# A change to a kernel

A Trainium2 kernel in raw Bass for eight cores. Each change is traced through the code before it is run; then its result is given, and at the end why.

## The reference

~~~python
import numpy as np
import jax
import jax.numpy as jnp
def _softmax(x, axis=-1):
    return jax.nn.softmax(x, axis=axis)
def _gelu(x):
    return jax.nn.gelu(x, approximate=True)
def _silu(x):
    return jax.nn.silu(x)
def _sigmoid(x):
    return jax.nn.sigmoid(x)
def _layernorm(x, axis=-1, eps=1e-5):
    m = jnp.mean(x, axis=axis, keepdims=True)
    v = jnp.var(x, axis=axis, keepdims=True)
    return (x - m) / jnp.sqrt(v + eps)
def _scatter_add(tgt, idx, src, axis=0):
    return tgt.at[idx].add(src)
def _segment_sum(src, seg, n):
    return jax.ops.segment_sum(src, seg, n)
kernel_name = 'mk_sandwich_d1_jaxref_1024_98165c'
def setup_inputs(seed: int = 0):
    np.random.seed(seed)
    _w = jnp.asarray
    def _L0_attn_setup():
        import jax, jax.numpy as jnp
        import numpy as np
        DIM = 1024
        STATE_DIM = 256
        SEL_HIDDEN = 512
        BATCH = 4
        SEQ = 4096
        key = jax.random.key(seed)
        ks = jax.random.split(key, 6)
        x = jax.random.normal(ks[0], (BATCH, SEQ, DIM), dtype=jnp.float32)
        W_in = jax.random.normal(ks[1], (STATE_DIM, DIM), dtype=jnp.float32) / np.sqrt(DIM)
        W_sel_in = jax.random.normal(ks[2], (SEL_HIDDEN, DIM), dtype=jnp.float32) / np.sqrt(DIM)
        W_sel_out = jax.random.normal(ks[3], (4 * STATE_DIM, SEL_HIDDEN), dtype=jnp.float32) / np.sqrt(SEL_HIDDEN)
        W_out = jax.random.normal(ks[4], (DIM, STATE_DIM), dtype=jnp.float32) / np.sqrt(STATE_DIM)
        d_param = jnp.ones((STATE_DIM,), dtype=jnp.float32)
        return {'x': x, 'W_in': W_in, 'W_sel_in': W_sel_in, 'W_sel_out': W_sel_out, 'W_out': W_out, 'd_param': d_param}
    _L0_attn_in = _L0_attn_setup()
    def _L0_ffn_setup():
        import jax, jax.numpy as jnp
        import numpy as np
        B, S, D_MODEL, D_HIDDEN = (4, 2048, 1024, 4096)
        def act_quant(x):
            scale = 127.0 / jnp.clip(jnp.max(jnp.abs(x), axis=-1, keepdims=True), 1e-05)
            return jnp.clip(jnp.round(x * scale), -128, 127) / scale
        def weight_quant(w):
            scale = 1.0 / jnp.clip(jnp.mean(jnp.abs(w)), 1e-05)
            return jnp.clip(jnp.round(w * scale), -1, 1) / scale
        def bit_linear(x, w):
            xq = x + jax.lax.stop_gradient(act_quant(x) - x)
            wq = w + jax.lax.stop_gradient(weight_quant(w) - w)
            return jnp.einsum('bsd,hd->bsh', xq, wq)
        def depthwise_conv1d(x_bcl, w, b):
            y = jax.lax.conv_general_dilated(x_bcl, w, window_strides=(1,), padding=[(1, 1)], dimension_numbers=('NCH', 'OIH', 'NCH'), feature_group_count=x_bcl.shape[1])
            return y + b[None, :, None]
        key = jax.random.key(seed)
        ks = jax.random.split(key, 5)
        lim1 = 1.0 / np.sqrt(D_MODEL)
        lim2 = 1.0 / np.sqrt(D_HIDDEN)
        limc = 1.0 / np.sqrt(3.0)
        return {'x': jax.random.normal(ks[0], (B, S, D_MODEL), dtype=jnp.float32), 'w1': jax.random.uniform(ks[1], (D_HIDDEN, D_MODEL), jnp.float32, -lim1, lim1), 'conv_w': jax.random.uniform(ks[2], (D_HIDDEN, 1, 3), jnp.float32, -limc, limc), 'conv_b': jax.random.uniform(ks[3], (D_HIDDEN,), jnp.float32, -limc, limc), 'w2': jax.random.uniform(ks[4], (D_MODEL, D_HIDDEN), jnp.float32, -lim2, lim2)}
    _L0_ffn_in = _L0_ffn_setup()
    _d = {
        "L0_attn_x": _L0_attn_in["x"],
        "L0_attn_W_in": _L0_attn_in["W_in"],
        "L0_attn_W_sel_in": _L0_attn_in["W_sel_in"],
        "L0_attn_W_sel_out": _L0_attn_in["W_sel_out"],
        "L0_attn_W_out": _L0_attn_in["W_out"],
        "L0_attn_d_param": _L0_attn_in["d_param"],
        "L0_ffn_w1": _L0_ffn_in["w1"],
        "L0_ffn_conv_w": _L0_ffn_in["conv_w"],
        "L0_ffn_conv_b": _L0_ffn_in["conv_b"],
        "L0_ffn_w2": _L0_ffn_in["w2"],
    }
    _x0 = _d["L0_attn_x"]
    _d["L0_attn_x"] = jax.random.normal(jax.random.fold_in(jax.random.key(seed), 1), (8, 4096, 1024), dtype=_x0.dtype)
    del _x0
    return _d
def reference(L0_attn_x, L0_attn_W_in, L0_attn_W_sel_in, L0_attn_W_sel_out, L0_attn_W_out, L0_attn_d_param, L0_ffn_w1, L0_ffn_conv_w, L0_ffn_conv_b, L0_ffn_w2):
    def _L0_attn_ref(x, W_in, W_sel_in, W_sel_out, W_out, d_param):
        import jax, jax.numpy as jnp
        import numpy as np
        DIM = 1024
        STATE_DIM = 256
        SEL_HIDDEN = 512
        BATCH = 4
        SEQ = 4096
        u = jnp.einsum('btd,nd->btn', x, W_in)
        sel_h = jax.nn.silu(jnp.einsum('btd,hd->bth', x, W_sel_in))
        gates = jnp.einsum('bth,gh->btg', sel_h, W_sel_out)
        a_raw, b_raw, c_raw, d_raw = jnp.split(gates, 4, axis=-1)
        a = jax.nn.sigmoid(a_raw)
        b = jnp.tanh(b_raw)
        c = jnp.tanh(c_raw)
        dg = jax.nn.sigmoid(d_raw)
        bu = b * u
        aT = jnp.swapaxes(a, 0, 1)
        buT = jnp.swapaxes(bu, 0, 1)
        h0 = jnp.zeros((x.shape[0], W_in.shape[0]), dtype=x.dtype)
        def step(h_prev, ab):
            a_t, bu_t = ab
            h_t = a_t * h_prev + bu_t
            return (h_t, h_t)
        _, hT = jax.lax.scan(step, h0, (aT, buT))
        h = jnp.swapaxes(hT, 0, 1)
        y = c * h + d_param[None, None, :] * dg * u
        return jnp.einsum('btn,dn->btd', y, W_out)
    def _L0_ffn_ref(x, w1, conv_w, conv_b, w2):
        import jax, jax.numpy as jnp
        import numpy as np
        B, S, D_MODEL, D_HIDDEN = (4, 2048, 1024, 4096)
        def act_quant(x):
            scale = 127.0 / jnp.clip(jnp.max(jnp.abs(x), axis=-1, keepdims=True), 1e-05)
            return jnp.clip(jnp.round(x * scale), -128, 127) / scale
        def weight_quant(w):
            scale = 1.0 / jnp.clip(jnp.mean(jnp.abs(w)), 1e-05)
            return jnp.clip(jnp.round(w * scale), -1, 1) / scale
        def bit_linear(x, w):
            xq = x + jax.lax.stop_gradient(act_quant(x) - x)
            wq = w + jax.lax.stop_gradient(weight_quant(w) - w)
            return jnp.einsum('bsd,hd->bsh', xq, wq)
        def depthwise_conv1d(x_bcl, w, b):
            y = jax.lax.conv_general_dilated(x_bcl, w, window_strides=(1,), padding=[(1, 1)], dimension_numbers=('NCH', 'OIH', 'NCH'), feature_group_count=x_bcl.shape[1])
            return y + b[None, :, None]
        h = bit_linear(x, w1)
        h = depthwise_conv1d(h.transpose(0, 2, 1), conv_w, conv_b)
        h = h.transpose(0, 2, 1)
        h = jax.nn.silu(h)
        return bit_linear(h, w2)
    x = L0_attn_x
    x = x + _layernorm(_L0_attn_ref(_layernorm(x, axis=-1), L0_attn_W_in, L0_attn_W_sel_in, L0_attn_W_sel_out, L0_attn_W_out, L0_attn_d_param), axis=-1)
    x = x + _layernorm(_L0_ffn_ref(_layernorm(x, axis=-1), L0_ffn_w1, L0_ffn_conv_w, L0_ffn_conv_b, L0_ffn_w2), axis=-1)
    return x
~~~

## The kernel

This version passes the check below. Parts that the changes do not touch are left out, as marked.

~~~python
import numpy as np
import concourse.bass as bass
import concourse.mybir as mybir
from contextlib import ExitStack
from concourse.bass_utils import run_bass_kernel_spmd
from concourse.alu_op_type import AluOpType as OP
F32 = mybir.dt.float32
BF16 = mybir.dt.bfloat16
F8 = mybir.dt.float8e4
AF = mybir.ActivationFunctionType
AX = mybir.AxisListType.X
D = 1024
T_TOK = 4096
HD = 4096
# ... lines 15 to 17 left out
RC = 12582912.0
NG = 32
NB = 16
NF = 8
NXS = 11
NH4 = 72
LAG = 6
class Q:
# ... lines 26 to 37 left out
    def wait(self, en, *toks):
        for s, v in self.fresh(en, toks):
            self.q[en].append(lambda e, S, s=s, v=v: e.wait_ge(S[s], v))
    def op(self, en, f, *toks, inc=True, attach=True):
        need = self.fresh(en, toks)
        on = need.pop() if need and attach and en != "t" else None
        for s, v in need:
            self.q[en].append(lambda e, S, s=s, v=v: e.wait_ge(S[s], v))
        sem = self.OWN[en] if inc else None
        if inc:
            self.cnt[sem] = self.cnt.get(sem, 0) + 1
# ... lines 49 to 54 left out
        self.q[en].append(emit)
        return (sem, self.cnt[sem]) if inc else None
    def dma(self, en, out, in_, sem, *toks):
        self.wait(en, *toks, (sem, self.cnt.get(sem, 0)))
        self.cnt[sem] = self.cnt.get(sem, 0) + 16
        self.q[en].append(lambda e, S: e.dma_start(out=out, in_=in_).then_inc(S[sem], 16))
        return (sem, self.cnt[sem])
    def all(self):
        return list(self.cnt.items())
def build_program():
# ... lines 65 to 70 left out
    w1T_h = nc.dram_tensor("w1T", [128, 8 * HD], F32, kind="ExternalInput").ap()
    w2T_h = nc.dram_tensor("w2T", [128, 32 * D], F32, kind="ExternalInput").ap()
    dp_h = nc.dram_tensor("dp", [128, 2], F32, kind="ExternalInput").ap()
    cw_h = nc.dram_tensor("cw", [128, 96], F32, kind="ExternalInput").ap()
# ... lines 75 to 81 left out
    def sb(name, cols, dt):
        at = place[0]
        place[0] = at + (cols * size[dt] + 31) // 32 * 32
        return nc.alloc_sbuf_tensor_at(name, [128, cols], dt, offset=at)
    w1q = sb("w1q", 8 * HD, F8)
    w2q_at = place[0]
    w2q = sb("w2q", 32 * D, F8)
    identf = sb("identf", 128, F32)
    identb = sb("identb", 128, BF16)
    ones = sb("ones", 128, F32)
    dp2 = sb("dp2", 2, F32)
    cwt = sb("cwt", 96, F32)
# ... lines 94 to 104 stand in the diff
    wsoT = sb("wsoT_b", 4 * D, BF16)
    woutT = sb("woutT_b", 2 * D, BF16)
    xinT = [sb("xinT%d" % k, 8 * 256, BF16) for k in range(2)]
    place[0] = both_end + 32 * 1024
    kw = [sb("kw%d" % k, D, F32) for k in range(2)]
    stgC = [sb("stgC%d" % k, D, F32) for k in range(4)]
# ... lines 111 to 113 left out
    selh = sb("selh", 4 * 256, BF16)
    u_sb = [sb("u_sb%d" % k, 512, BF16) for k in range(2)]
    ad = sb("ad", 1024, F32)
    bcg = sb("bcg", 1024, BF16)
    bu = sb("bu", 512, F32)
# ... lines 119 to 125 stand in the diff
    place[0] = w2q_at
    stg = [sb("stg%d" % k, D, F32) for k in range(8)]
    assert place[0] <= w2q_at + 32 * D
    place[0] = both_end
    h4 = sb("h4", NH4 * 512, BF16)
    xqT = [xqT0, sb("xqT1", 4096, BF16)]
# ... lines 132 to 136 left out
    amax = sb("amax", 512, BF16)
    bc2 = [sb("bc2_%d" % k, 512, BF16) for k in range(2)]
    x2q = [sb("x2q%d" % k, D, F32) for k in range(2)]
    kqB = sb("kqB", D, F32)
    xqmB = sb("xqmB", D, BF16)
# ... lines 142 to 149 stand in the diff
    assert max(a_end, b_end) <= nc.sbuf_usable_end, (a_end, b_end, nc.sbuf_usable_end)
    ps = lambda name, cols: st_.enter_context(nc.psum_tensor(name, [128, cols], F32))
    with st_:
        pF = ps("pF", 2048)
        pO = ps("pO", 1024)
        pT0 = ps("pT0", 512)
        pT1 = ps("pT1", 512)
        pT0b = pT0.ap().bitcast(BF16).rearrange("p (k t) -> p k t", k=8)
        pT1b = pT1.ap().bitcast(BF16).rearrange("p (k t) -> p k t", k=8)
# ... lines 159 to 161 left out
        rcc = consts[:, 0:1]
        nrc = consts[:, 3:4]
        one1 = ones[:, 0:1]
# ... lines 165 to 172 left out
        V = lambda f, *t, **kw_: q.op("v", f, *t, **kw_)
        A = lambda f, *t, **kw_: q.op("a", f, *t, **kw_)
        G = lambda f, *t, **kw_: q.op("g", f, *t, **kw_)
        P = lambda f, *t, **kw_: q.op("t", f, *t, **kw_)
        G(lambda e: e.memset(consts[:, 0:1], RC))
        G(lambda e: e.memset(consts[:, 1:2], -0.5))
        g_nrc = G(lambda e: e.memset(consts[:, 3:4], -RC))
        t = G(lambda e: e.memset(ones[:, :], 1.0))
        G(lambda e: e.memset(nmean[:, 0:1], 0.0))
        g_nm0 = G(lambda e: e.memset(nmean[:, NG + 1:NG + 2], 0.0))
        g_idf = G(lambda e: e.affine_select(
# ... lines 184 to 189 stand in the diff
        d_wso = q.dma("g", wsoT[:, :], wsoT_h[:, :], "wa2")
        d_small = [q.dma("sy", dp2[:, :], dp_h[:, :], "sm0"),
                   q.dma("sy", cwt[:, :], cw_h[:, :], "sm1"),
                   q.dma("sy", cbt[:, :], cb_h[:, :], "sm2")]
        v_dp2 = V(lambda e: e.tensor_scalar_mul(dp2[:, :], dp2[:, :], 0.5), d_small[0])
        Z = lambda n=NG + 2: [None] * n
        x_ld, v_st1, g_nm, g_r1, g_c, a_xn, p_t1, v_t1 = (Z(), Z(), Z(), Z(), Z(), Z(), Z(),
                                                                Z())
        p_u, p_sel, a_u, a_selh, p_bc, p_ad, a_bc, a_ad = (Z(), Z(), Z(), Z(), Z(), Z(), Z(), Z())
        v_bu, v_du, v_ch, v_y = Z(), Z(), Z(), Z()
        p_o, v_st2, g_r2, v_x2, d_x2 = Z(), Z(), Z(), Z(), Z()
        v_mx, a_sq, g_r3, v_a1, a_k, v_xq, p_t2, a_t2 = Z(), Z(), Z(), Z(), Z(), Z(), Z(), Z()
        pT1_free = [None]
        a_junk = [None]
        def slot(gi):
            return xs[gi % NXS]
        def load_x(gi):
            if gi >= NG:
                return
            old = gi - NXS
            x_ld[gi] = q.dma("sy", slot(gi)[:, 0:D], x_h[128 * gi:128 * (gi + 1), :],
                             "xl%d" % (gi % NXS),
                             *((a_k[old], d_x2[old], v_mx[old], a_sq[old]) if old >= 0 else ()))
        def cols(name, k, n):
            for j in range(n):
                sc(name, n * k + j)
            at = col[(name, n * k)]
            return sm[:, at:at + n]
        def ln1_stats(gi):
            X, k = slot(gi), gi % 2
            both = cols("bn1", k, 12)
            old = v_st1[gi - 2] if gi >= 2 else None
            V(lambda e: e.bn_stats(both[:, 0:6], X[:, 0:512]), x_ld[gi], old)
            t = V(lambda e: e.bn_stats(both[:, 6:12], X[:, 512:1024]))
            v_st1[gi] = V(lambda e: e.bn_aggr(X[:, D:D + 2], both), t)
        def ln1_chain(gi):
            X, r1, ee, nm = slot(gi), sc("r1", gi % 2), sc("e1", gi % 2), nmean[:, gi + 1:gi + 2]
            t = G(lambda e: e.tensor_scalar(ee, X[:, D + 1:D + 2], EPS, None, OP.add), v_st1[gi])
            g_nm[gi] = G(lambda e: e.tensor_scalar(nm, X[:, D:D + 1], -1.0, None, OP.mult))
            g_r1[gi] = G(lambda e: e.tensor_tensor(r1, ee, nhalf, OP.pow), t)
        def ln1_center(gi):
            X, nm = slot(gi), nmean[:, gi + 1:gi + 2]
            g_c[gi] = G(lambda e: e.tensor_scalar(X[:, 0:D], X[:, 0:D], nm, one1, OP.add, OP.mult), g_nm[gi])
        def ln1_xn(gi):
            a_xn[gi] = A(lambda e: e.activation(
                xn[gi % 2][:, :], slot(gi)[:, 0:D], AF.Identity, scale=sc("r1", gi % 2)),
                p_t1[gi - 2] if gi >= 2 else None, g_r1[gi], g_c[gi])
        def ln1_T(gi):
            q.wait("t", v_idb, a_xn[gi], v_t1[gi - 1] if gi else None)
            for k in range(8):
                p_t1[gi] = P(lambda e, k=k: e.transpose(
                    pT0b[:, k, :], xn[gi % 2][:, 128 * k:128 * (k + 1)], identb[:, :]),
                    inc=(k == 7))
        def ln1_Tev(gi):
            b, s = gi // 2, gi % 2
            dst = xinT[b % 2].ap().rearrange("p (k t) -> p k t", k=8)[:, :, 128 * s:128 * (s + 1)]
            v_t1[gi] = V(lambda e: e.tensor_copy(dst, pT0b[:, :, :]),
# ... lines 247 to 257 stand in the diff
            q.wait("t", d_wsel, a_bc[b - 1] if b else None)
            for m in range(4):
                for k in range(8):
                    p_sel[b] = P(lambda e, m=m, k=k: e.matmul(
                        pF[:, 256 * m:256 * (m + 1)],
                        wselT[:, 512 * k + 128 * m:512 * k + 128 * (m + 1)],
# ... lines 264 to 271 stand in the diff
        def gates_mm(b):
            def quad(at, order):
                for gi_, m in enumerate(order):
                    for k in range(4):
                        t = P(lambda e, gi_=gi_, m=m, k=k: e.matmul(
                            pF[:, at + 256 * gi_:at + 256 * (gi_ + 1)],
                            wsoT[:, 1024 * k + 128 * m:1024 * k + 128 * (m + 1)],
                            selh[:, 256 * k:256 * (k + 1)], start=(k == 0), stop=(k == 3)),
                            inc=(gi_ == 3 and k == 3))
# ... lines 281 to 287 stand in the diff
                        v_ch[b - 1] if b else None, p_bc[b])
        def ad_ev(b):
            a_ad[b] = A(lambda e: e.activation(ad[:, :], pF[:, 1024:2048], AF.Tanh, scale=0.5),
                        v_y[b - 1] if b else None, p_ad[b])
        def recur(b):
            par = b % 2
            u, h, ho, y = u_sb[par], hsc[par], hsc[1 - par], ysb[par]
            t_a = V(lambda e: e.tensor_scalar(ad[:, 0:512], ad[:, 0:512], 0.5, 0.5, OP.mult, OP.add),
                    a_ad[b], v_y[b - 1] if b else None)
            v_bu[b] = V(lambda e: e.tensor_tensor(bu[:, :], bcg[:, 0:512], u[:, :], OP.mult),
                        a_bc[b], a_u[b])
            v_du[b] = V(lambda e: e.scalar_tensor_tensor(
                ad[:, 512:1024], ad[:, 512:1024], 1.0, u[:, :], OP.add, OP.mult), a_u[b])
            for n in range(2):
                init = 0.0 if b == 0 else ho[:, 256 * n + 255:256 * n + 256]
                t = V(lambda e, n=n, init=init: e.tensor_tensor_scan(
                    h[:, 256 * n:256 * (n + 1)], ad[:, 256 * n:256 * (n + 1)],
                    bu[:, 256 * n:256 * (n + 1)], init, OP.mult, OP.add), t_a, v_bu[b])
            v_ch[b] = V(lambda e: e.tensor_tensor(ch[:, :], bcg[:, 512:1024], h[:, :], OP.mult), t)
            for n in range(2):
                v_y[b] = V(lambda e, n=n: e.scalar_tensor_tensor(
                    y[:, 256 * n:256 * (n + 1)], ad[:, 512 + 256 * n:512 + 256 * (n + 1)],
                    dp2[:, n:n + 1], ch[:, 256 * n:256 * (n + 1)], OP.mult, OP.add),
                    v_dp2, p_o[2 * b - 3] if b >= 2 else None, v_ch[b], v_du[b])
        def out_mm(gi):
            b, s = gi // 2, gi % 2
            y = ysb[b % 2]
            q.wait("t", a_wout, v_y[b], v_x2[gi - 1] if gi else None)
            for n in range(2):
                for jj in range(2):
                    p_o[gi] = P(lambda e, n=n, jj=jj: e.matmul(
# ... lines 319 to 321 left out
                        start=(n == 0), stop=(n == 1)), inc=(n == 1 and jj == 1))
# ... lines 323 to 328 left out
        def out_chain(gi):
            mv, r2, ee = cols("m2", gi % 2, 2), sc("r2", gi % 2), sc("e2", gi % 2)
            t = G(lambda e: e.tensor_scalar(ee, mv[:, 1:2], EPS, None, OP.add), v_st2[gi])
            g_r2[gi] = G(lambda e: e.tensor_tensor(r2, ee, nhalf, OP.pow), t)
        def out_res(gi):
            X = slot(gi)
            v_x2[gi] = V(lambda e: e.scalar_tensor_tensor(
                X[:, 0:D], pO[:, :], sc("r2", gi % 2), X[:, 0:D], OP.mult, OP.add),
                g_r2[gi], a_xn[gi])
# ... lines 338 to 341 left out
        def ln3_max(gi, src):
            v_mx[gi] = V(lambda e: e.tensor_reduce(sc("mx", gi % 2), src[:, 0:D], AX, OP.max,
                                                   apply_absolute_value=True),
                         v_x2[gi], xq_ld[gi])
        def ln3_sq(gi, src, jk):
            a_junk[0] = a_sq[gi] = A(lambda e: e.activation(
                jk[:, :], src[:, 0:D], AF.Square, accum_out=sc("ssq", gi % 2)),
                a_junk[0], v_x2[gi], xq_ld[gi], attach=False)
        def ln3_chain(gi):
            k = gi % 2
            e3, r3, ssq = sc("e3", k), sc("r3", k), sc("ssq", k)
            t = G(lambda e: e.tensor_scalar(e3, ssq, 1.0 / D, EPS, OP.mult, OP.add), a_sq[gi])
            g_r3[gi] = G(lambda e: e.tensor_tensor(r3, e3, nhalf, OP.pow), t)
        def ln3_fin(gi):
            k = gi % 2
            mx, r3, mab, inv, a1, g1 = [sc(n, k) for n in ("mx", "r3", "mab", "inv", "a1", "g1")]
            t = V(lambda e: e.tensor_scalar(mab, mx, r3, 1e-5, OP.mult, OP.max),
                  v_mx[gi], g_r3[gi])
            t2 = V(lambda e: e.reciprocal(inv, mab), t)
            V(lambda e: e.tensor_scalar(g1, mab, 1.0 / 127.0, None, OP.mult))
            v_a1[gi] = V(lambda e: e.tensor_scalar(a1, r3, inv, 127.0, OP.mult, OP.mult), t2)
        def quant_k(gi, src, kq):
            a_k[gi] = A(lambda e: e.activation(kq[:, :], src[:, 0:D], AF.Identity,
                                               bias=rcc, scale=sc("a1", gi % 2)),
                        v_xq[gi - 1] if gi else None, v_a1[gi])
        def quant_x(gi, kq, xqm):
            v_xq[gi] = V(lambda e: e.tensor_scalar(xqm[:, :], kq[:, :], -RC, sc("g1", gi % 2),
                                                   OP.add, OP.mult),
                         p_t2[gi - 1] if gi else None, a_k[gi])
        def quant_T(gi, xqm):
            q.wait("t", v_xq[gi], pT1_free[0])
            for c in range(8):
                p_t2[gi] = P(lambda e, c=c: e.transpose(
                    pT1b[:, c, :], xqm[:, 128 * c:128 * (c + 1)], identb[:, :]),
                    inc=(c == 7))
        def quant_Tev(gi, dst, *toks):
            pT1_free[0] = a_t2[gi] = A(lambda e: e.activation(
                dst.rearrange("p (k t) -> p k t", k=8), pT1b[:, :, :], AF.Identity),
# ... lines 380 to 388 stand in the diff
            while n_issued[0] < min(upto, len(order)):
                k = n_issued[0]
                h, p = order[k]
# ... lines 392 to 415 stand in the diff
                                                   apply_absolute_value=True), *toks)
            a_junk[0] = A(lambda e: e.activation(junk[:, :], S_[:, :], AF.Abs, accum_out=c),
# ... lines 418 to 446 stand in the diff
            c = sc("wom", n)
            t = V(lambda e, n=n, c=c: e.reduce_sum(c, wo_f[n][:, :], AX), d_wo)
            t = V(lambda e, c=c: e.tensor_scalar(c, c, -1.0 / D, None, OP.mult), t)
            a_wout = A(lambda e, n=n, c=c: e.activation(
                woutT[:, D * n:D * (n + 1)], wo_f[n][:, :], AF.Identity, bias=c), t)
        q.wait("a", g_nrc, a_wout)
        work = weight_work()
# ... lines 454 to 456 left out
        grp = lambda n: n if 0 <= n < NG else None
        for H in range(NG + 7):
            gT, go, gs, gk, gq = (grp(H - d) for d in (1, 6, 7, 8, 9))
            gs, gk, gq = (g if g is not None and g < 4 else None for g in (gs, gk, gq))
            bu_ = (H - 3) // 2 if H % 2 == 1 and 0 <= (H - 3) // 2 < NB else None
            bg = (H - 4) // 2 if H % 2 == 0 and 0 <= (H - 4) // 2 < NB else None
            br = (H - 5) // 2 if H % 2 == 1 and 0 <= (H - 5) // 2 < NB else None
            load_x(H + 2)
            if grp(H - 7) is not None:
                store_x2(H - 7)
            if gs is not None:
                ln3_sq(gs, slot(gs), junk)
                ln3_max(gs, slot(gs))
            if go is not None:
                out_mm(go)
            if gT is not None:
                ln1_T(gT)
            if H < NG:
                ln1_stats(H)
                ln1_chain(H)
            if go is not None:
                out_stats(go)
                out_chain(go)
            if H < NG:
                ln1_center(H)
            if gT is not None:
                ln1_Tev(gT)
            if gq is not None:
                quant_T(gq, xqmA)
# ... lines 486 to 492 stand in the diff
            if bg is not None:
                gates_mm(bg)
                bc_ev(bg)
            if gq is not None:
                quant_Tev(gq, xqT0[:, D * gq:D * (gq + 1)])
            if H < NG:
                ln1_xn(H)
# ... lines 500 to 506 stand in the diff
                out_res(go)
            if H < 8:
                next(work, None)
            if bu_ is not None:
# ... lines 511 to 520 stand in the diff
        g_re, g_sv = Z(NW // 4), Z(NW // 4)
        v_q, p_w2 = Z(NW), Z(NW)
        v_bc2, v_amax, v_g2 = Z(NF + 1), Z(NF + 1), Z(NF + 1)
        x2_ld, d_out = Z(NG + 2), Z(NG + 2)
# ... lines 525 to 539 stand in the diff
        def load_x2q(gi):
            if gi < NG:
                xq_ld[gi] = q.dma("sy", x2q[gi % 2][:, :], x2_h[128 * gi:128 * (gi + 1), :],
                                  "xq%d" % (gi % 2), a_k[gi - 2])
        def w1_mm(n):
            f, c = n // 32, n % 32
            xT = xqT[f % 2].ap().rearrange("p (g k t) -> p g k t", g=4, k=8)
            q.wait("t", a_t2[4 * f + 3], a_ev[n - 2] if n >= 2 else None)
            for k in range(8):
                p_w1[n] = P(lambda e, k=k: e.matmul(
                    bankW1[n % 2], w1q[:, HD * k + 128 * c:HD * k + 128 * (c + 1)],
                    xT[:, :, k, :], start=(k == 0), stop=(k == 7)),
                    inc=(k == 7))
        def evac(n):
            a_ev[n] = A(lambda e: e.activation(hp3[:, n % 8, 2:514], bankW1[n % 2], AF.Identity),
                        *((v_stt[n - 8], a_bt[n - 8], g_sv[n // 4 - 2]) if n >= 8 else ()), p_w1[n])
        def restore(s):
            f, c, b = s // 8, 4 * (s % 8), 4 * (s % 2)
            g_re[s] = G(lambda e: e.tensor_copy(hp3[:, b:b + 4, 0:2], hs4[:, (f + 1) % 2, c:c + 4, :]),
                        *((v_stt[4 * s - 5], a_bt[4 * s - 5]) if s >= 2 else ()),
                        g_sv[s - 8] if f else g_z)
        def save(s):
            f, c, b = s // 8, 4 * (s % 8), 4 * (s % 2)
            g_sv[s] = G(lambda e: e.tensor_copy(hs4[:, f % 2, c:c + 4, :], hp3[:, b:b + 4, 512:514]),
                        g_re[s - 8] if f else None, a_ev[4 * s + 3])
        def tap1(n):
            c = n % 32
            a_bt[n] = A(lambda e: e.activation(bt[n % 3][:, :], hp3[:, n % 8, 1:513], AF.Identity,
                                               scale=cwt[:, 3 * c + 1:3 * c + 2]),
                        v_cv[n - 3] if n >= 3 else None, a_ev[n], g_re[n // 4])
        def conv0(n):
            c, H_ = n % 32, h43[:, ring(n), :]
            old = n - NH4
            v_ts[n] = V(lambda e: e.tensor_scalar(H_, hp3[:, n % 8, 0:512], cwt[:, 3 * c:3 * c + 1],
                                                  cbt[:, c:c + 1], OP.mult, OP.add),
                        p_w2[32 * (old // 32) + 24 + (old % 32) // 4] if old >= 0 else None,
                        g_re[n // 4], a_ev[n])
        def conv2(n):
            c, H_ = n % 32, h43[:, ring(n), :]
            v_stt[n] = V(lambda e: e.scalar_tensor_tensor(
                H_, hp3[:, n % 8, 2:514], cwt[:, 3 * c + 2:3 * c + 3], H_, OP.mult, OP.add), v_ts[n])
        def conv1(n):
            H_ = h43[:, ring(n), :]
            v_cv[n] = V(lambda e: e.tensor_tensor(H_, H_, bt[n % 3][:, :], OP.add),
# ... lines 584 to 586 left out
        def silu(n):
            a_si[n] = a_si[n - 1] = A(lambda e: e.activation(pair(n), pair(n), AF.Silu), v_cv[n])
# ... lines 589 to 605 left out
        def absmax_T(f):
            q.wait("t", v_amax[f], v_sc[f - 1] if f else None)
# ... lines 608 to 610 left out
        def cols4(name, f):
            c = [sc(name, 4 * (f % 2) + g) for g in range(4)]
            at = col[(name, 4 * (f % 2))]
            return sm[:, at:at + 4]
        def scales(f):
# ... lines 616 to 618 left out
            t2 = V(lambda e: e.reciprocal(inv, mab), t)
            V(lambda e: e.tensor_scalar(g2, mab, wcons[:, 2:3], 1.0 / 127.0, OP.mult, OP.mult))
            v_g2[f] = v_sc[f] = V(lambda e: e.tensor_scalar(s2, inv, 127.0, None, OP.mult), t2)
        def bcast(f):
            s2 = cols4("sc2", f)
            q.wait("t", v_sc[f], pT1_free[0])
# ... lines 625 to 635 left out
        def quant_mul(m):
            f, g, j = m // 32, (m % 32) // 8, m % 8
            n = 32 * f + 4 * j + 3
            q_tok[m] = V(lambda e: e.tensor_tensor(
                piece(m), piece(m),
                bc2[f % 2][:, 128 * g:128 * (g + 1)].unsqueeze(1).to_broadcast([128, 4, 128]),
                OP.mult), a_si[n], v_mm[n], v_bc2[f])
        def quant_rnd(m):
            v_q[m] = V(lambda e: e.tensor_scalar(piece(m), piece(m), RC, -RC, OP.add, OP.add),
                       q_tok[m])
        def w2_mm(m):
# ... lines 647 to 649 left out
            q.wait("t", v_q[m], *(v_w2q[4 * j:4 * j + 4] if m < 8 else ()),
                   a_fa[Gx - 2] if Gx >= 2 and j == 0 else None)
            for c in range(4 * j, 4 * j + 4):
                for jj in range(2):
                    p_w2[m] = P(lambda e, c=c, jj=jj: e.matmul(
                        pb[:, 512 * jj:512 * (jj + 1)],
                        h43[:, ring(32 * f + c), 128 * g:128 * (g + 1)],
                        w2q[:, D * c + 512 * jj:D * c + 512 * (jj + 1)],
                        start=(c == 0), stop=(c == 31)), inc=(c == 4 * j + 3 and jj == 1))
        def rows(Gx):
            if Gx == 0:
                return 1, 128, 0
            if Gx == NG:
                return 0, 1, T_TOK - 1
            return 0, 128, 128 * Gx - 1
        def load_x2(Gx):
            if Gx > NG:
# ... lines 667 to 671 left out
        def fin_stats(Gx):
            np_ = 1 if Gx == NG else 128
# ... lines 674 to 679 left out
            V(lambda e: e.bn_stats(sm[0:np_, c0:c0 + 6], pb[0:np_, 0:512]),
              v_fs[Gx - 1] if Gx else None, p_w2[8 * Gx + 7] if Gx < NG else p_last[0])
# ... lines 682 to 684 left out
        def fin_chain(Gx):
            np_ = 1 if Gx == NG else 128
            f, g, k = Gx // 4, Gx % 4, Gx % 2
            if Gx == NG:
                g2 = sc("g2x")[0:1, :]
            else:
                g2 = cols4("g2", f)[:, g:g + 1]
            mF, vF = sc("mF", 0)[0:np_, :], sc("mF", 1)[0:np_, :]
            eF, rs, rF, bF = [sc(n, k)[0:np_, :] for n in ("eF", "rsF", "rF", "bF")]
# ... lines 694 to 700 stand in the diff
            t = G(lambda e: e.tensor_scalar(bF, mF, rF, m1, OP.mult, OP.subtract), t)
            g_fc[Gx] = G(lambda e: e.tensor_scalar(bF, bF, -1.0, None, OP.mult), t)
        def fin_apply(Gx):
            np_ = 1 if Gx == NG else 128
            k = Gx % 2
            pb, Y, X2 = pairW2[Gx % 2], yev[Gx % 2], x2r[Gx % 2]
            a_fa[Gx] = A(lambda e: e.activation(
                Y[0:np_, :], pb[0:np_, :], AF.Identity, bias=sc("bF", k)[0:np_, :],
                scale=sc("rF", k)[0:np_, :]),
                d_out[Gx - 2] if Gx >= 2 else fin_ready[0], g_fc[Gx])
            g_fo[Gx] = G(lambda e: e.tensor_tensor(Y[0:np_, :], Y[0:np_, :], X2[0:np_, 0:D], OP.add),
# ... lines 712 to 716 left out
        p_last, v_lastg, v_hxq = [None], [None], [None]
        def last_hidden():
            cw3 = cwt.ap().rearrange("p (c j) -> p c j", j=3)
            h0, h1 = hs4[:, (NF - 1) % 2, :, 0], hs4[:, (NF - 1) % 2, :, 1]
            X0, X1 = hx[:, 0:32], hx[:, 32:64]
            t0 = V(lambda e: e.tensor_tensor(X0, h0, cw3[:, :, 0], OP.mult), g_sv[NW // 4 - 1])
            t1 = V(lambda e: e.tensor_tensor(X1, h1, cw3[:, :, 1], OP.mult))
            t0 = V(lambda e: e.tensor_tensor(X0, X0, cbt[:, :], OP.add), t0)
            t0 = V(lambda e: e.tensor_tensor(X0, X0, X1, OP.add), t0, t1)
            t0 = A(lambda e: e.activation(X0, X0, AF.Silu), t0)
            mc = sc("mxx")
            t1 = V(lambda e: e.tensor_reduce(mc, X0, AX, OP.max, apply_absolute_value=True), t0)
            t1 = P(lambda e: e.matmul(pT0[0:1, 0:128], mc, identf[:, :], start=True, stop=True),
                   t1, v_sc[NF - 1])
            m1, i1, s1, g1 = [sc(n)[0:1, :] for n in ("mabx", "invx", "scx", "g2x")]
            t1 = V(lambda e: e.tensor_reduce(m1, pT0[0:1, 0:128], AX, OP.max), t1)
            t1 = V(lambda e: e.tensor_scalar(m1, m1, 1e-5, None, OP.max), t1)
            t2 = V(lambda e: e.reciprocal(i1, m1), t1)
            v_lastg[0] = V(lambda e: e.tensor_scalar(g1, m1, wcons[0:1, 2:3], 1.0 / 127.0,
                                                     OP.mult, OP.mult))
            t2 = V(lambda e: e.tensor_scalar(s1, i1, 127.0, None, OP.mult), t2)
            t2 = P(lambda e: e.matmul(pT1[:, 0:1], ones[0:1, :], s1, start=True, stop=True),
                   t2, v_bc2[NF - 1])
            t2 = V(lambda e: e.tensor_copy(mc, pT1[:, 0:1]), t2)
            t2 = V(lambda e: e.tensor_scalar(X0, X0, mc, RC, OP.mult, OP.add), t2)
            v_hxq[0] = V(lambda e: e.tensor_scalar(hxq[:, :], X0, -RC, None, OP.add), t2)
        def last_mm():
            pb = pairW2[NG % 2]
            q.wait("t", v_hxq[0], a_fa[NG - 2])
            for c in range(32):
                for jj in range(2):
                    p_last[0] = P(lambda e, c=c, jj=jj: e.matmul(
                        pb[0:1, 512 * jj:512 * (jj + 1)], hxq[:, c:c + 1],
                        w2q[:, D * c + 512 * jj:D * c + 512 * (jj + 1)],
                        start=(c == 0), stop=(c == 31)), inc=(c == 31 and jj == 1))
# ... lines 752 to 754 left out
        for n in range(NW + 32 + LAG + 8):
# ... lines 756 to 775 left out
            gq, r = 4 + n // 8, n % 8
            if gq < NG:
                if r == 1:
                    ln3_sq(gq, x2q[gq % 2], junkB)
                    ln3_max(gq, x2q[gq % 2])
                if r == 2:
                    ln3_chain(gq)
                if r == 3:
                    ln3_fin(gq)
                    quant_k(gq, x2q[gq % 2], kqB)
                    load_x2q(gq + 2)
                if r == 4:
                    quant_x(gq, kqB, xqmB)
                if r == 5:
                    quant_T(gq, xqmB)
                if r == 6:
                    quant_Tev(gq, xqT[gq // 4 % 2][:, D * (gq % 4):D * (gq % 4 + 1)],
                              p_w1[32 * (gq // 4 - 2) + 31] if gq >= 8 else None)
            cv = n - 1 if 0 <= n - 1 < NW else None
            mq = m + 1 if 0 <= m + 1 < NW else None
            mx = n - 3 if n % 2 == 0 and 0 <= n - 3 < NW else None
            if mq is not None:
                quant_mul(mq)
            if cv is not None:
                conv0(cv)
            if mx is not None:
                minmax(mx, 0)
            if mq is not None:
                quant_rnd(mq)
            if cv is not None:
                conv2(cv)
            if mx is not None:
                minmax(mx, 1)
            if cv is not None:
# ... lines 810 to 814 left out
            next(work, None)
            if n == 31:
                q.wait("v", v_w2q[31], wk_free[127], *kw_free)
# ... lines 818 to 824 left out
            if m >= 8 and m % 8 == 0 and m // 8 - 1 < NG:
                fin_stats(m // 8 - 1)
                fin_chain(m // 8 - 1)
            if m >= 10 and m % 8 == 2 and (m - 10) // 8 < NG:
                fin_apply((m - 10) // 8)
            if m >= 11 and m % 8 == 3 and (m - 11) // 8 < NG:
# ... lines 831 to 834 left out
        fin_stats(NG)
        fin_chain(NG)
        fin_apply(NG)
        fin_store(NG)
        q.wait("sy", *q.all())
# ... lines 840 to 862 left out
def _host_layout(inputs):
# ... lines 864 to 875 left out
    cw = np.asarray(inputs["L0_ffn_conv_w"], f32)[:, 0, :]
# ... lines 877 to 899 left out
~~~

## The check

Each version is built for the chip and then run in the instruction-level simulator with its race detector on. The run must end, and the outputs must be finite and agree with the reference within bounds. A version can fail by a data race, a semaphore race, a deadlock, NaN or inf, wrong values, a read of memory that it has not written, or a refusal by the build. The simulator fills memory that was never written with NaN and refuses most reads of bytes that still belong to an earlier tile. The race detector takes semaphore waits and drains, with what follows from them, as order. Queue order serves between TensorE's matmuls and transposes, except in the row-tile case below; on another engine it does not order a compute instruction's write after an earlier compute instruction's read, whatever the distance. It also counts as data races, when nothing orders them, two engines on one PSUM bank and 32-partition quadrant, reads included; two matmuls from different row tiles of one tiling mode into one bank and quadrant; and two Pool instructions in which different Q7 cores both read or both write the same 16 partitions, the cores being counted from each operand's start partition. A wait on an engine's compute instruction covers its earlier compute instructions. Most reads of SBUF or PSUM bytes last written under another tensor's name are refused, padding included.

## Change 1, to the kernel above

~~~diff
--- before.py
+++ after.py
@@ -94,11 +94,13 @@
     cbt = sb("cbt", 32, F32)
     wcons = sb("wcons", 4, F32)
     consts = sb("consts", 8, F32)
-    wsum = sb("wsum", 36, F32)
+    wsum = sb("wsum", 128, F32)
     nmean = sb("nmean", NG + 2, F32)
     meanS = sb("meanS", NG + 1, F32)
     sm = sb("sm", 256, F32)
     xqT0 = sb("xqT0", 4096, BF16)
+    shift = sb("shift", 128, F32)
+    wrap = sb("wrap", 128, F32)
     both_end = place[0]
     winT = sb("winT_b", 8 * NST, BF16)
     wselT = sb("wselT_b", 8 * SEL, BF16)
@@ -119,7 +121,7 @@
     hsc = [sb("hsc%d" % k, 512, F32) for k in range(2)]
     ch = sb("ch", 512, F32)
     ysb = [sb("ysb%d" % k, 512, BF16) for k in range(2)]
-    kqA = sb("kqA", D, F32)
+    kqA = stgC[3]
     xqmA = sb("xqmA", D, BF16)
     junk = sb("junk", D, BF16)
     a_end = place[0]
@@ -142,8 +144,6 @@
     junkB = sb("junkB", D, BF16)
     hx = sb("hx", 64, F32)
     hxq = sb("hxq", 32, BF16)
-    shift = sb("shift", 128, F32)
-    wrap = sb("wrap", 128, F32)
     yev = [sb("yev%d" % k, D, F32) for k in range(2)]
     x2r = [sb("x2r%d" % k, D, F32) for k in range(2)]
     b_end = place[0]
@@ -184,6 +184,10 @@
             identf[:, :], ones[:, :], [[1, 128]], OP.is_equal, 0.0,
             base=0, channel_multiplier=-1), t)
         q.wait("g", g_idf)
+        g_sh = G(lambda e: e.affine_select(shift[:, :], ones[:, :], [[1, 128]], OP.is_equal, 0.0,
+                                           base=-1, channel_multiplier=-1))
+        g_wr = G(lambda e: e.affine_select(wrap[:, :], ones[:, :], [[1, 128]], OP.is_equal, 0.0,
+                                           base=127, channel_multiplier=-1))
         v_idb = V(lambda e: e.tensor_copy(identb[:, :], identf[:, :]), g_idf)
         d_win = q.dma("g", winT[:, :], winT_h[:, :], "wa0")
         d_wsel = q.dma("g", wselT[:, :], wselT_h[:, :], "wa1")
@@ -247,11 +251,11 @@
                          p_sel[b - 2] if b >= 2 else None, p_t1[gi])
         def usel_mm(b):
             xT = xinT[b % 2]
-            q.wait("t", v_t1[2 * b + 1], d_win, a_ad[b - 1] if b else None)
+            q.wait("t", v_t1[2 * b + 1], d_win, pT1_free[0])
             for n in range(2):
                 for k in range(8):
                     p_u[b] = P(lambda e, n=n, k=k: e.matmul(
-                        pF[:, 1024 + 256 * n:1024 + 256 * (n + 1)],
+                        pT1[:, 256 * n:256 * (n + 1)],
                         winT[:, 256 * k + 128 * n:256 * k + 128 * (n + 1)],
                         xT[:, 256 * k:256 * (k + 1)], start=(k == 0), stop=(k == 7)),
                         inc=(n == 1 and k == 7))
@@ -264,8 +268,8 @@
                         xT[:, 256 * k:256 * (k + 1)], start=(k == 0), stop=(k == 7)),
                         inc=(m == 3 and k == 7))
         def u_ev(b):
-            a_u[b] = A(lambda e: e.activation(u_sb[b % 2][:, :], pF[:, 1024:1536], AF.Identity),
-                       v_du[b - 2] if b >= 2 else None, p_u[b])
+            pT1_free[0] = a_u[b] = A(lambda e: e.activation(u_sb[b % 2][:, :], pT1[:, :], AF.Identity),
+                                     v_du[b - 2] if b >= 2 else None, p_u[b])
         def selh_ev(b):
             a_selh[b] = A(lambda e: e.activation(selh[:, :], pF[:, 0:1024], AF.Silu),
                           p_ad[b - 1] if b else None, p_sel[b])
@@ -281,7 +285,7 @@
                 return t
             q.wait("t", d_wso, a_selh[b])
             p_bc[b] = quad(0, (2, 3, 4, 5))
-            q.wait("t", a_u[b])
+            q.wait("t", a_ad[b - 1] if b else None)
             p_ad[b] = quad(1024, (0, 1, 6, 7))
         def bc_ev(b):
             a_bc[b] = A(lambda e: e.activation(bcg[:, :], pF[:, 0:1024], AF.Tanh),
@@ -380,9 +384,10 @@
                 p_t2[gi], *toks)
         v_w1q, v_w2q, v_mean = Z(34), Z(34), {}
         wk_free, n_issued = {}, [0]
-        order = ([(0, p) for p in range(32)] + [(h, p) for p in range(32) for h in (1, 2)]
-                 + [(3, p) for p in range(32)])
-        landed = {}
+        order = ([(0, p) for p in range(32)] + [(2, p) for p in range(3)]
+                 + [t_ for p in range(29) for t_ in ((1, p), (2, p + 3))]
+                 + [(1, p) for p in range(29, 32)] + [(3, p) for p in range(32)])
+        landed, p_mean = {}, []
         def stage(k):
             return (stg[k % 8], "wp%d" % (k % 8)) if k < 96 else (stgC[k % 4], "wc%d" % (k % 4))
         def issue(upto):
@@ -392,24 +397,35 @@
                 src = w1T_h if h < 2 else w2T_h
                 S_, sem = stage(k)
                 landed[k] = q.dma("sy", S_[:, :], src[:, D * p:D * (p + 1)], sem,
-                                  wk_free.get(k - 8 if k < 96 else k - 4 if k >= 100 else None))
+                                  wk_free.get(k - 8 if k < 96 else k - 4 if k >= 100 else None),
+                                  v_xq[3] if k == 99 else None)
                 n_issued[0] += 1
-        def mean_of(parts, k):
-            t = V(lambda e: e.reduce_sum(wsum[:, 32 + k:33 + k], wsum[:, 0:32], AX), *parts)
-            t = P(lambda e: e.matmul(pT1[:, 0:1], ones[:, :], wsum[:, 32 + k:33 + k],
-                                     start=True, stop=True), t, pT1_free[0])
+        def mean_begin(parts, k):
+            at = 64 * k
+            t = V(lambda e: e.reduce_sum(wsum[:, at + 32:at + 33], wsum[:, at:at + 32], AX), *parts)
+            pT1_free[0] = P(lambda e: e.matmul(pT1[:, 0:1], ones[:, :], wsum[:, at + 32:at + 33],
+                                               start=True, stop=True), t, pT1_free[0])
+            p_mean.append(pT1_free[0])
+        def mean_end(k):
             t = V(lambda e: e.tensor_scalar(wcons[:, 2 * k:2 * k + 1], pT1[:, 0:1],
-                                            1.0 / (D * HD), 1e-5, OP.mult, OP.max), t)
+                                            1.0 / (D * HD), 1e-5, OP.mult, OP.max), p_mean[k])
             pT1_free[0] = t
-            return V(lambda e: e.reciprocal(wcons[:, 2 * k + 1:2 * k + 2],
-                                            wcons[:, 2 * k:2 * k + 1]), t)
-        def rounded(k, dst, src, scale, *toks):
-            kf = kw[k % 2]
-            wk_free[k] = G(lambda e: e.tensor_scalar(kf[:, :], src[:, :], scale, rcc,
-                                                     OP.mult, OP.add), kw_free[k % 2], landed[k], *toks)
-            kw_free[k % 2] = A(lambda e: e.activation(dst, kf[:, :], AF.Sign, bias=nrc,
-                                                      saturate=False), wk_free[k])
-            return kw_free[k % 2]
+            v_mean[k] = V(lambda e: e.reciprocal(wcons[:, 2 * k + 1:2 * k + 2],
+                                                 wcons[:, 2 * k:2 * k + 1]), t)
+        n_kw = [0]
+        late = []
+        def rounded(k, dst, src, scale, put, *toks):
+            r = n_kw[0] % 2
+            n_kw[0] += 1
+            kf = kw[r]
+            wk_free[k] = t = G(lambda e: e.tensor_scalar(kf[:, :], src[:, :], scale, rcc,
+                                                         OP.mult, OP.add),
+                               kw_free[r], landed[k], *toks)
+            def sign():
+                kw_free[r] = A(lambda e: e.activation(dst, kf[:, :], AF.Sign, bias=nrc,
+                                                      saturate=False), t)
+                put(kw_free[r])
+            late.append(sign)
         def abs_sum(c, S_, on_v, *toks):
             if on_v:
                 return V(lambda e: e.tensor_reduce(c, S_[:, :], AX, OP.add,
@@ -418,29 +434,48 @@
                           a_junk[0], *toks, attach=False)
             return a_junk[0]
         kw_free = [None, None]
+        kw_free = [None, None]
         def weight_work():
-            sums, rk = [], 0
+            sums = []
             for k, (h, p) in enumerate(order):
                 issue(k + 8 if k < 88 else 100 if k < 96 else k + 4)
                 S_ = stage(k)[0]
+                while late:
+                    late.pop(0)()
                 if h in (0, 2):
-                    t = abs_sum(wsum[:, p:p + 1], S_, False, v_mean.get(0) if h else None,
-                                landed[k])
-                    wk_free[k] = t
-                    sums.append(t)
+                    wk_free[k] = abs_sum(wsum[:, 64 * (h // 2) + p:64 * (h // 2) + p + 1], S_, False,
+                                         landed[k])
+                    sums.append(wk_free[k])
                 elif h == 1:
-                    v_w1q[p] = rounded(k, w1q[:, D * p:D * (p + 1)], S_, wcons[:, 1:2], v_mean[0])
+                    rounded(k, w1q[:, D * p:D * (p + 1)], S_, wcons[:, 1:2],
+                            lambda t, p=p: v_w1q.__setitem__(p, t), v_mean[0])
                 else:
-                    v_w2q[p] = rounded(k, w2q[:, D * p:D * (p + 1)], S_, wcons[:, 3:4], v_mean[1],
-                                       wk_free[88 + p // 4])
+                    rounded(k, w2q[:, D * p:D * (p + 1)], S_, wcons[:, 3:4],
+                            lambda t, p=p: v_w2q.__setitem__(p, t), v_mean[1],
+                            wk_free[88 + p // 4])
                 if p == 31 and h in (0, 2):
-                    v_mean[h // 2] = mean_of(sums, h // 2)
+                    mean_begin(sums, h // 2)
                     sums = []
-                    if h == 0:
-                        v_mean["cw"] = V(lambda e: e.tensor_scalar(
-                            cwt[:, :], cwt[:, :], wcons[:, 0:1], None, OP.mult),
-                            d_small[1], v_mean[0])
+                if (h, p) == (2, 1):
+                    mean_end(0)
+                    v_mean["cw"] = V(lambda e: e.tensor_scalar(
+                        cwt[:, :], cwt[:, :], wcons[:, 0:1], None, OP.mult),
+                        d_small[1], v_mean[0])
+                if (h, p) == (1, 30):
+                    mean_end(1)
                 yield
+            while late:
+                late.pop(0)()
+            yield
+        def mean_late():
+            P(lambda e: e.matmul(pT1[:, 0:NG + 1], shift[:, :], nmean[:, 1:NG + 2],
+                                 start=True, stop=False),
+              g_sh, g_wr, g_nm0, g_nm[NG - 1], pT1_free[0], inc=False)
+            t = P(lambda e: e.matmul(pT1[:, 0:NG + 1], wrap[:, :], nmean[:, 0:NG + 1],
+                                     start=False, stop=True))
+            pT1_free[0] = v_mS[0] = V(lambda e: e.tensor_scalar(
+                meanS[:, :], pT1[:, 0:NG + 1], -1.0, None, OP.mult), t)
+        v_mS = [None]
         wo_f = (kqA, kw[0])
         for n in range(2):
             d_wo = q.dma("sy", wo_f[n][:, :], woutT_h[:, D * n:D * (n + 1)], "wa3")
@@ -486,7 +521,8 @@
             if gk is not None:
                 quant_k(gk, slot(gk), kqA)
                 quant_x(gk, kqA, xqmA)
-            next(work, None)
+            if H < NG + 3:
+                next(work, None)
             if bu_ is not None:
                 usel_mm(bu_)
                 u_ev(bu_)
@@ -500,7 +536,8 @@
             if gs is not None:
                 ln3_chain(gs)
                 ln3_fin(gs)
-            next(work, None)
+            if H < NG + 3:
+                next(work, None)
             if br is not None:
                 recur(br)
             if go is not None:
@@ -511,10 +548,12 @@
                 selh_ev(bu_)
             if bg is not None:
                 ad_ev(bg)
-            if H < 8 or H % 2:
+            if H < 8 or H % 2 and H < NG:
                 next(work, None)
+            if H == NG + 2:
+                mean_late()
         for en in ("sy", "v", "a", "g", "t"):
-            q.wait(en, *q.all())
+            q.wait(en, *[t for t in q.all() if t[0][:2] != "wc"])
         NW = 32 * NF
         p_w1, a_ev, a_bt, v_ts, v_stt, v_cv, a_si, v_mm = (Z(NW), Z(NW), Z(NW), Z(NW), Z(NW),
                                                          Z(NW), Z(NW), Z(NW))
@@ -525,15 +564,6 @@
         v_fs, g_fc, a_fa, g_fo = Z(NG + 2), Z(NG + 2), Z(NG + 2), Z(NG + 2)
         bankW1 = [pO[:, 0:512], pO[:, 512:1024]]
         pairW2 = [pF[:, 0:1024], pF[:, 1024:2048]]
-        t = G(lambda e: e.affine_select(shift[:, :], ones[:, :], [[1, 128]], OP.is_equal, 0.0,
-                                        base=-1, channel_multiplier=-1))
-        t2 = G(lambda e: e.affine_select(wrap[:, :], ones[:, :], [[1, 128]], OP.is_equal, 0.0,
-                                         base=127, channel_multiplier=-1))
-        P(lambda e: e.matmul(pT1[:, 0:NG + 1], shift[:, :], nmean[:, 1:NG + 2],
-                             start=True, stop=False), t, t2, inc=False)
-        t = P(lambda e: e.matmul(pT1[:, 0:NG + 1], wrap[:, :], nmean[:, 0:NG + 1],
-                                 start=False, stop=True))
-        pT1_free[0] = v_mS = V(lambda e: e.tensor_scalar(meanS[:, :], pT1[:, 0:NG + 1], -1.0, None, OP.mult), t)
         g_z = G(lambda e: e.memset(hs4[:, 1, :, :], 0.0))
         def ring(n):
             return n % NH4
@@ -694,7 +724,7 @@
             m1 = meanS[0:np_, Gx:Gx + 1]
             old = a_fa[Gx - 2] if Gx >= 2 else None
             t = G(lambda e: e.tensor_scalar(eF, vF, g2, g2, OP.mult, OP.mult), v_fs[Gx],
-                  v_g2[f] if Gx < NG else v_lastg[0], old, v_mS)
+                  v_g2[f] if Gx < NG else v_lastg[0], old, v_mS[0])
             t = G(lambda e: e.tensor_scalar(eF, eF, EPS, None, OP.add), t)
             t = G(lambda e: e.tensor_tensor(rs, eF, nhalf[0:np_, :], OP.pow), t)
             t = G(lambda e: e.tensor_scalar(rF, rs, g2, None, OP.mult), t)
~~~

### Trace

1. The diff in order.
   - `wsum` goes from 36 to 128 columns.
   - `shift` and `wrap` move from the phase B area to the shared area.
   - `kqA` becomes an alias of `stgC[3]`.
   - The two `affine_select` fills move to the start.
   - `usel_mm` writes u into `pT1[:, 0:512]` instead of `pF[:, 1024:1536]`, and waits on `pT1_free[0]` instead of `a_ad[b - 1]`.
   - `u_ev` reads `pT1` and sets `pT1_free[0]`.
   - `gates_mm` waits on `a_ad[b-1]` before its second quad.
   - The weight order interleaves h=1 and h=2, and `mean_of` is split into `mean_begin` and `mean_end`.
   - `rounded` defers its Sign through `late`.
   - `mean_late` runs at H = 34.
   - Three `next(work)` calls are gated.
   - The phase barrier drops the "wc" semaphores, and `v_mS` becomes a list.

2. Space. The shared area grows by 512-144 = 368 bytes plus 1024 for `shift` and `wrap`. Phase A loses 4096 bytes of `kqA`, so it shrinks. Phase B loses 1024 and gains 1392, a net 368 bytes. The total cannot be formed from the printed lines, and the growth is small.

3. `shift` and `wrap` read `ones`. `q.wait("g", g_idf)` precedes them, and g_idf follows the memset of `ones`. Both are shared, so nothing overlays them. `mean_late` waits on `g_sh, g_wr, g_nm0, g_nm[NG - 1]`, and the last of these covers the earlier Pool writes of `nmean`. Every column that the two matmuls read has a writer.

4. `kqA = stgC[3]`. Its users are the first W_out load and `quant_k`/`quant_x` for groups 0 to 3 (H = 8 to 11). Stage 99 also lands in `stgC[3]`. Its DMA carries `v_xq[3] if k == 99`, and it is issued when item 88 runs. Items per H are 4 for H < 8, then, up to H = 31, 2 on even H and 3 on odd H. H = 30 runs 87 and 88, so `v_xq[3]` is already set. The last read is ordered before the DMA, and the name is the same.

5. Mean 0 in `pT1`. Item 31 is the fourth call of H = 7, after `usel_mm(2)`. `mean_end(0)` comes at (2,1), item 33, at H = 8. H = 8 has no bu_ and no gq, so nothing touches the bank in between.

6. Mean 1. (2,31) is item 35+57 = 92. H = 31 runs 89 to 91 and H = 32 runs 92 and 93. H = 33 runs 94, which is (1,30) with `mean_end(1)`, at the first `next(work)`. That call stands before `usel_mm(15)`. The column is read first, and `pT1_free` then holds the V token.

7. Another user of `pT1` in this phase is `quant_T`, through `pT1b`, eight blocks of 128 bf16, the whole 2 KiB bank. Does `usel_mm` ever fall between `quant_T` and `quant_Tev`? The loop body reads, in order: `quant_T(gq, xqmA)`; then `quant_k`, `quant_x`, `next(work)`; then `usel_mm(bu_)`, `u_ev(bu_)`; then `gates_mm`, `bc_ev`; then `quant_Tev(gq, ...)`. So `usel_mm` does stand between the two whenever both gq and bu_ exist.

8. Real numbers. gq = H-9 gives 0 at H = 9, 1 at 10, 2 at 11 and 3 at 12. bu_ = (H-3)//2 on odd H gives 3 at H = 9 and 4 at H = 11. At H = 9 `quant_T(0)` waits on `v_xq[0]` and the V token from `mean_end(0)`, then fills the bank and sets `p_t2[0]`. It does not touch `pT1_free[0]`; only `quant_Tev` does. `usel_mm(3)` then waits on `v_t1[7]`, d_win and that same old V token, which is already satisfied. It writes `pT1[:, 0:256]` and `pT1[:, 256:512]` with start=True on k = 0, replacing all 2 KiB. The transposed group 0 is gone.

9. Is this a race? The two PE writes go in queue order, which the check accepts for TensorE. `u_ev(3)` waits on `p_u[3]`, and `quant_Tev(0)` stands later on the same ScalarE queue, so its read also follows the matmuls. Both are reads by one engine. The next writer waits on `pT1_free[0] = a_t2[0]`. Every pair is ordered, so the detector has nothing to report here; the data is simply wrong on every schedule.

10. What does `quant_Tev(0)` read? It reads fp32 values of u through a bf16 view of the same tensor, so every second element is the low half of an fp32 word. Those low halves are mantissa bits of a sum of 1024 bf16 products, close to uniform. A bf16 pattern is Inf or NaN when its eight exponent bits are all ones, one in 256. Each partition has 512 low halves, so 128 partitions give 65536 of them and about 256 Inf or NaN patterns. The Identity activation to bf16 `xqT0` keeps them. The same happens to group 2 at H = 11 with `usel_mm(4)`.

11. Where do they go? `w1_mm(0)` to `w1_mm(31)` contract `xT[:, :, k, :]` over all partitions. A token column with one NaN gives NaN in all 128 output rows of every c, and Inf times weights of mixed sign gives NaN or Inf too. About four bad patterns fall on each affected token of group 0. `evac`, the conv, Silu and `w2_mm` carry them into `pF` and the output rows. Huge finite bf16 values appear as well, but NaN comes with them.

12. The rest, briefly. `gates_mm` now waits on `a_ad[b-1]` before refilling `pF[:, 1024:2048]`, which replaces the wait taken from `usel_mm`. u in `pT1` is read before the next `usel_mm`, through `pT1_free = a_u`. The `late` queue is drained at the next item. Items 96 and 97 run at H = 34, 98 at n = 0 and 127 at n = 29, and the flush comes at n = 30. `v_w2q[31]` is therefore set before the wait at n = 31. The "wc" loads that the barrier drops land in `stgC`, at 40 to 56 KiB inside `h4`. Ring slots from 40 on are written after n = 31, behind `wk_free[127]`. These close.

13. Weighing. The one fault is the overwrite of `pT1` between `quant_T` and `quant_Tev` at H = 9 and H = 11. It is certain on every schedule, and every access in it is ordered. A hang would need an unmet token, and none appears: all tokens there come from earlier instructions. The forecast is a failure in which reinterpreted fp32 bits put NaN or Inf into `xqT0` and from there into the output. Plain finite wrong values are the second possibility.

Verdict before the run: it produces NaN or inf (chance of passing: 3 in 100).

### Result

The version produced NaN or inf.

~~~text
NonfiniteError: pT1 has 255 nan elements, 0.194549560546875%
~~~

## Trying a fix

Steps 8 and 10 found it. The message counts 255 NaN in `pT1`, 0.1945 % of the 131072 bf16 elements of `pT1b`, close to the predicted 256. `usel_mm` must follow `quant_Tev`, so the read moves up beside `quant_T`; u can then keep `pT1`.

~~~diff
--- before.py
+++ after.py
@@ -519,4 +519,5 @@
             if gq is not None:
                 quant_T(gq, xqmA)
+                quant_Tev(gq, xqT0[:, D * gq:D * (gq + 1)])
             if gk is not None:
                 quant_k(gk, slot(gk), kqA)
@@ -530,6 +531,4 @@
                 gates_mm(bg)
                 bc_ev(bg)
-            if gq is not None:
-                quant_Tev(gq, xqT0[:, D * gq:D * (gq + 1)])
             if H < NG:
                 ln1_xn(H)
~~~

With the move, `pT1_free[0]` is `a_t2[gq]` before `usel_mm` is written, at H = 9 and H = 11, so its matmuls wait for the read. `quant_Tev` needs only `p_t2[gq]`, whose waits all name earlier instructions, so no cycle arises. No memory is added. The two mean columns are read outside H = 9 to 12. The remaining risk is a fault that the NaN hid, perhaps in the second phase or in left-out lines, and it looks small. Chance of passing: 86 in 100.

The patched version passed the check.

The pass confirms that reading the transposes before `usel_mm` cures the loss; the patched version was not run on a chip. The change stays whole, with u in `pT1`. At H = 9 and H = 11 the u matmuls now wait for `quant_Tev`. "`usel_mm` must follow `quant_Tev`" is too strong: `quant_T` placed after `u_ev`, with `quant_x` moved behind it, would also keep the transposes.

## Why change 1 failed

The deciding rule comes from the code: a free token set only at evacuation does not protect a filled bank from a writer issued before that evacuation. Before change 1, u went to `pF[:, 1024:1536]`, and `usel_mm` never touched `pT1`. By the Trainium skill's page on PSUM, matmul writes land in issue order and `first_mm` overwrites, so a chip would lose the transposes too (not run).

The trace in hindsight. The forecast of the trace was right, and by the true cause. Steps 7 and 8 decided it, and step 10's estimate fits the count reported.

Step 2 is false: "a net 368 bytes" and, for `wsum`, "512-144 = 368". `sb` rounds 144 up to 160, so the growth is 352 and the shared area gains 1376, not 1392. Step 1 lists the interleaving of h=1 and h=2 as a change, but the old order already interleaved them; the diff puts h=2 three pieces ahead. Nothing depended on either.

The item counts of steps 4 to 6 and 12 recount correctly. The first result settles which outcome comes first: NaN read from `pT1`, ahead of any output. That run stopped early and left most of step 12's closures untested; the patched version ran through them and passed.

To carry over. When a result is moved into a PSUM bank that another producer and reader already share, list every write issued between that producer and its reader. Check also that the read is issued before the next writer takes the free token. A token set at the fill would only order the two writes and would not save the data.
